# A change to a kernel

A Trainium2 kernel in Tile for eight cores. Each change is traced through the code before it is run; then its result is given, and at the end why.

## The inputs

From the reference program:

~~~python
kernel_name = 'mk_macaron_d2_jaxref_r4_25161d'
~~~

The reference program's inputs, by name, type and shape, before any split over the cores:

~~~text
L0_attn_x: bfloat16 [4, 512, 512]
L0_attn_qkv: bfloat16 [512, 1536]
L0_attn_o_proj: bfloat16 [512, 512]
L0_attn_gamma: bfloat16 [512]
L0_attn_beta: bfloat16 [512]
L0_ffn_W1: bfloat16 [2048, 512]
L0_ffn_W2: bfloat16 [512, 2048]
L0_ffn_W3: bfloat16 [2048, 512]
L1_attn_B: bfloat16 [256, 512]
L1_attn_C: bfloat16 [512, 256]
L1_attn_D: bfloat16 [512]
L1_ffn_gate_w: bfloat16 [1408, 512]
L1_ffn_up_w: bfloat16 [1408, 512]
L1_ffn_down_w: bfloat16 [512, 1408]
L1_ffn_gate_s: bfloat16 [1408]
L1_ffn_up_s: bfloat16 [1408]
L1_ffn_down_s: bfloat16 [512]
~~~

## The kernel

This version passes the check below.

~~~python
import numpy as np
import ml_dtypes
import concourse.bass as bass
from concourse import mybir
from concourse.masks import make_identity
from concourse.replica_groups import get_hbm_peer
BF = mybir.dt.bfloat16
F32 = mybir.dt.float32
ALU = mybir.AluOpType
ACT = mybir.ActivationFunctionType
AX = mybir.AxisListType
P = 128
D = 512
EPS = 1e-5
MASKED = -1e30
ALL = ("core_a", "core_b", "hbm")
GROUPS = [list(range(8))]
def input_shard_spec():
    return {
        "L0_attn_x": (("core_a", "core_b"), None, None),
        "L0_ffn_W1": (ALL, None),
        "L0_ffn_W2": (ALL, None),
        "L0_ffn_W3": (ALL, None),
        "L0_attn_o_proj": (None, "hbm"),
        "L1_attn_B": (ALL, None),
        "L1_attn_C": (ALL, None),
        "L1_ffn_gate_w": (ALL, None),
        "L1_ffn_up_w": (ALL, None),
        "L1_ffn_down_w": (ALL, None),
        "L1_ffn_gate_s": (ALL,),
        "L1_ffn_up_s": (ALL,),
        "L1_ffn_down_s": (ALL,),
    }
def _hadamard(n):
    h = np.ones((1, 1), np.float32)
    while h.shape[0] < n:
        h = np.block([[h, h], [h, -h]])
    return h
def _tables():
    had = _hadamard(P)
    had16 = np.kron(np.eye(8, dtype=np.float32), _hadamard(16))
    const = np.concatenate([had, had16], axis=1).astype(ml_dtypes.bfloat16)
    tri = np.where(np.arange(P)[None, :] <= np.arange(P)[:, None], 0.0, MASKED)
    zero = np.zeros((P, P))
    dead = np.full((P, P), MASKED)
    rows = []
    for h in range(2):
        rows.append(
            np.concatenate(
                [tri, zero if h else dead, zero, tri, zero, dead if h else zero], axis=1
            )
        )
    mask = np.concatenate(rows, axis=0).astype(ml_dtypes.bfloat16)
    return const, mask
def kernel(tc, ins, outs):
    nc = tc.nc
    out = outs[0]
    ins = {k: v[tuple(slice(None) for _ in v.shape)] for k, v in ins.items()}
    const_np, mask_np = _tables()
    const_d = nc.inline_tensor(const_np, name="k_const")
    mask_d = nc.inline_tensor(mask_np, name="k_mask")
    import contextlib
    with contextlib.ExitStack() as es:
        wp = es.enter_context(tc.sbuf_pool(name="wp", bufs=1))
        sp = es.enter_context(tc.sbuf_pool(name="sp", bufs=2))
        ps = es.enter_context(tc.psum_pool(name="ps", bufs=2))
        def psum(tag, shape, dt=F32):
            return ps.tile(shape, dt, name=f"ps_{tag}", tag=tag)
        es.enter_context(tc.manual_schedule())
        ident_t = wp.tile([P, P], BF, name="ident")
        make_identity(nc, ident_t[:])
        ident = ident_t[:]
        w1n = wp.tile([P, 2, D], BF, name="w1n", tag="w1n")
        w3n = wp.tile([P, 2, D], BF, name="w3n", tag="w3n")
        for k in range(2):
            rows = slice(k * P, (k + 1) * P)
            nc.sync.dma_start(out=w1n[:, k, :], in_=ins["L0_ffn_W1"][rows, :])
            nc.scalar.dma_start(out=w3n[:, k, :], in_=ins["L0_ffn_W3"][rows, :])
        const = wp.tile([P, 2 * P], BF, name="const")
        nc.sync.dma_start(out=const[:], in_=const_d[:, :])
        had = const[:, 0:P]
        had16 = const[:, P : 2 * P]
        pid_sc = nc.scalar.partition_id()
        h_sc = nc.scalar.snap(pid_sc % 2)
        x_in = ins["L0_attn_x"]
        xb = [wp.tile([P, D], BF, name=f"xb{t}") for t in range(2)]
        nc.scalar.dma_start(out=xb[0][:], in_=x_in[0, bass.ds(h_sc * P, P), :])
        nc.scalar.dma_start(out=xb[1][:], in_=x_in[0, bass.ds(384 - h_sc * P, P), :])
        half2 = wp.tile([P, 2], F32, name="half2")
        nc.gpsimd.memset(half2[:], -0.5)
        half = half2[:, 0:1]
        srow = wp.tile([16, P], BF, name="srow")
        nc.gpsimd.memset(srow[:], 0.0)
        m13 = [wp.tile([P, 1024], BF, name=f"m13_{k}", tag=f"m13_{k}") for k in range(2)]
        W1a = wp.tile([P, 8, 4, P], BF, name="W1a")
        W3a = wp.tile([P, 8, 4, P], BF, name="W3a")
        W13 = wp.tile([P, 8, 2, 4, P], BF, name="W13")
        m2 = wp.tile([P, 16, 64], BF, name="m2")
        W2g = wp.tile([P, 8, 16, 64], BF, name="W2g")
        NI = 176
        mgu = wp.tile([P, 8, NI], BF, name="mgu")
        GU = wp.tile([P, 8, 8, NI], BF, name="GU")
        NM = 1472
        mm = wp.tile([P, NM], BF, name="mm")
        MM = wp.tile([P, 8, NM], BF, name="MM")
        kvp = [wp.tile([P, 8, P], BF, name=f"kvp{t}") for t in range(2)]
        oall = [wp.tile([P, 8, D], BF, name=f"oall{t}") for t in range(2)]
        shared = [W1a[:], W3a[:], W13[:], W2g[:], GU[:], MM[:]] + [w[:] for w in kvp + oall]
        cc = es.enter_context(tc.collective(replica_groups=GROUPS, shared_outs=shared, sems=15))
        flat = "R p f -> S p R f"
        def gather(i, dst, src, acq):
            inc = cc.remote_dma_broadcast_einops(dst, src, remote_sem=cc.sems[i], repeat=flat)
            cc.wait_inc(cc.sems[i], inc, acquire=[acq])
        qkv = ins["L0_attn_qkv"]
        wqv = wp.tile([P, 3 * D], BF, name="wqv", tag="wqv")
        wo = wp.tile([P, 4, 256], BF, name="wo")
        nc.sync.dma_start(out=srow[0:4, :], in_=ins["L0_attn_gamma"].rearrange("(k p) -> k p", p=P))
        nc.sync.dma_start(out=srow[4:8, :], in_=ins["L0_attn_beta"].rearrange("(k p) -> k p", p=P))
        nc.sync.dma_start(out=srow[12:13, 0:64], in_=ins["L1_ffn_down_s"].unsqueeze(0))
        for w, nm in enumerate(("gate", "up")):
            ss = ins[f"L1_ffn_{nm}_s"].unsqueeze(0)
            nc.sync.dma_start(out=srow[8 + 2 * w : 9 + 2 * w, :], in_=ss[:, 0:P])
            nc.sync.dma_start(out=srow[9 + 2 * w : 10 + 2 * w, 0:48], in_=ss[:, P:NI])
        pid_sp = nc.sync.partition_id()
        h_sp, dk_sp = nc.sync.snap(pid_sp % 2), nc.sync.snap(pid_sp // 2)
        w2n = wp.tile([P, 8, P], BF, name="w2n", tag="w2n")
        wk = wp.tile([P, 2, D], BF, name="wk", tag="wk")
        dnn = wp.tile([64, 1408], BF, name="dnn")
        bn_ = wp.tile([32, D], BF, name="bn_")
        cn_ = wp.tile([64, 256], BF, name="cn_")
        gun = wp.tile([P, 4, D], BF, name="gun")
        mask = wp.tile([P, 768], BF, name="mask")
        dvec = wp.tile([P, D], BF, name="dvec")
        def second_loads():
            nc.gpsimd.memset(w2n[0:1, 0:1, 0:1], 0.0)
            nc.sync.dma_start(
                out=w2n[:], in_=ins["L0_ffn_W2"].flatten().rearrange("(j p l) -> p j l", j=8, p=P)
            )
            nc.sync.dma_start(out=wqv[:], in_=qkv[bass.ds(dk_sp * P, P), :])
            nc.sync.dma_start(out=wo[:], in_=ins["L0_attn_o_proj"].rearrange("(k p) n -> p k n", p=P))
            nc.sync.dma_start(
                out=wk[:], in_=qkv[bass.ds(h_sp * 256, 256), D : 2 * D].rearrange("(k p) n -> p k n", p=P)
            )
            nc.sync.dma_start(out=dnn[:], in_=ins["L1_ffn_down_w"][:, :])
            nc.sync.dma_start(out=bn_[:], in_=ins["L1_attn_B"][:, :])
            nc.sync.dma_start(out=cn_[:], in_=ins["L1_attn_C"][:, :])
        def late_loads():
            nc.gpsimd.memset(mask[0:1, 0:1], 0.0)
            nc.sync.dma_start(out=mask[:], in_=mask_d[bass.ds(h_sp * P, P), :])
            for w, nm in enumerate(("gate", "up")):
                src = ins[f"L1_ffn_{nm}_w"]
                nc.sync.dma_start(out=gun[:, 2 * w, :], in_=src[0:P, :])
                nc.sync.dma_start(out=gun[0:48, 2 * w + 1, :], in_=src[P:NI, :])
            nc.sync.dma_start(out=dvec[:], in_=ins["L1_attn_D"].partition_broadcast(P))
        def half_stats(st, x, h):
            nc.vector.bn_stats(out=st[:, h, :], in_=x[:, h * 256 : (h + 1) * 256])
        def new_stats(t):
            return sp.tile([P, 2, 6], F32, name=f"st{t}")
        def ln_start(st, attn=False):
            mv = sp.tile([P, 2], F32, name="mv")
            nc.vector.bn_aggr(out=mv[:], in_=st[:])
            ve = sp.tile([P, 2], F32, name="ve")
            n = 1
            if attn:
                nc.vector.tensor_scalar(
                    out=ve[:, 0:1], in0=mv[:, 1:2], scalar1=1.0 + EPS, scalar2=EPS * EPS, op0=ALU.mult, op1=ALU.add
                )
                n = 2
            nc.vector.tensor_scalar(
                out=ve[:, n - 1 : n], in0=mv[:, 1:2], scalar1=EPS, scalar2=None, op0=ALU.add
            )
            r = sp.tile([P, 2], F32, name="r")
            nc.gpsimd.tensor_tensor(out=r[:, 0:n], in0=ve[:, 0:n], in1=half2[:, 0:n], op=ALU.pow)
            return mv, r
        def normalize(x, mv, r):
            z = sp.tile([P, D], BF, name="z")
            nc.vector.tensor_scalar(
                out=z[:], in0=x, scalar1=mv[:, 0:1], scalar2=r[:, 0:1], op0=ALU.subtract, op1=ALU.mult
            )
            return z
        def transpose(z):
            pt = psum("tp", [P, 4, P], BF)
            for k in range(4):
                nc.tensor.transpose(pt[:, k, :], z[:, k * P : (k + 1) * P], ident)
            return pt
        def ln_T(x, st, t):
            yield 0, 0, 0
            mv, r = ln_start(st)
            yield 0, 2.1, 0
            z = normalize(x, mv, r)
            yield 0.3, 0.75, 0
            pt = transpose(z)
            zT = sp.tile([P, 4, P], BF, name=f"zT{t}")
            nc.vector.tensor_copy(zT[:], pt[:])
            return z, zT
        def up(zT, nchunk, lhs, t, nb=None, hook=None):
            hid = wp.tile([P, 16, P], BF, name=f"hid{t}", tag=f"hid{t}")
            groups = [(c, min(4, nchunk - c)) for c in range(0, nchunk, 4)]
            order = [(i, w) for i in range(len(groups)) for w in range(2)]
            if nb:
                order[0:4] = [(0, 0), (1, 0), (0, 1), (1, 1)]
            s = {}
            lat = 0.6
            for i, w in order:
                c0, n = groups[i]
                yield n * 0.265, lat, nb[w if i < 2 else 2] if nb else 0
                lat = 0
                dst = psum("gu"[w], [P, 4, P])
                for j in range(n):
                    for k in range(4):
                        nc.tensor.matmul(
                            dst[:, j, :], lhsT=lhs(c0 + j, w, k), rhs=zT[:, k, :],
                            start=k == 0, stop=k == 3,
                        )
                if w == 0:
                    s[i] = sp.tile([P, 4, P], BF, name=f"s{t}")
                    nc.scalar.activation(s[i][:, 0:n, :], dst[:, 0:n, :], ACT.Silu)
                    continue
                nc.vector.tensor_tensor(
                    out=hid[:, c0 : c0 + n, :], in0=s[i][:, 0:n, :], in1=dst[:, 0:n, :], op=ALU.mult
                )
                if hook:
                    hook(i)
            return hid
        def ffn(x, zT, which, stage, t, nb=None, last=False, hook=None):
            n = 16 if which == 0 else 11
            lhs, rhs = (lhs0, rhs0) if which == 0 else (lhs1, rhs1)
            hid = yield from up(zT, n, lhs, t, nb, hook)
            y = sp.tile([P, D], BF if last else F32, name=f"x{stage}_{t}", tag=f"xl{t}" if last else f"x{t}")
            for h in range(2):
                cols = slice(h * 256, (h + 1) * 256)
                for c0 in range(0, n, 8):
                    m = min(8, n - c0)
                    yield m * 0.132, 0, nb[3] if nb else 0
                    if c0 == 0:
                        acc = psum("acc", [P, 256])
                    for c in range(c0, c0 + m):
                        nc.tensor.matmul(
                            acc[:], lhsT=hid[:, c, :], rhs=rhs(c, h), start=c == 0, stop=c == n - 1
                        )
                nc.vector.tensor_tensor(out=y[:, cols], in0=acc[:], in1=x[:, cols], op=ALU.add)
                if last:
                    yield from store(y, t, h)
                else:
                    if h == 0:
                        st = new_stats(t)
                    half_stats(st, y, h)
            return None if last else (y[:], st)
        scal = wp.tile([P, 16], F32, name="scal")
        gus = scal[:, 8:12].rearrange("p (w q) -> p w q", w=2)
        dns = scal[0:64, 12:13]
        def prep():
            for hk in range(2):
                yield 0.9, 0, 0
                pt = psum("tp", [P, 8, P], BF)
                for w, src in enumerate((w1n, w3n)):
                    for dk in range(4):
                        nc.tensor.transpose(
                            pt[:, w * 4 + dk, :], src[:, hk, dk * P : (dk + 1) * P], ident
                        )
                nc.vector.tensor_copy(m13[hk][:, 0:512], pt[:, 0:4, :].rearrange("p a b -> p (a b)"))
                nc.scalar.copy(m13[hk][:, 512:1024], pt[:, 4:8, :].rearrange("p a b -> p (a b)"))
                if hk == 0:
                    for w, wt in enumerate((W1a, W3a)):
                        gather(
                            (0, 13)[w], wt[:].rearrange("p r b c -> p r (b c)"),
                            m13[0][:, 512 * w : 512 * w + 512], wt[:],
                        )
                    second_loads()
            fqv = wp.tile([P, 8, P], BF, name="fqv")
            fk = wp.tile([P, 4, 2, P], BF, name="fk")
            yield 0, 0, T_G1
            gather(1, W13[:].rearrange("p r a b c -> p r (a b c)"), m13[1][:], W13[:])
            yield 0.9, 0, T_WQV
            pt = psum("tp", [P, 8, P], BF)
            for j in range(4):
                nc.tensor.transpose(pt[:, j, :], wqv[:, j * P : (j + 1) * P], ident)
                nc.tensor.transpose(pt[:, 4 + j, :], wqv[:, 2 * D + j * P : 2 * D + (j + 1) * P], ident)
            nc.vector.tensor_copy(fqv[:], pt[:])
            yield 0.8, 0, T_W2N
            t1 = wp.tile([P, 8, P], BF, name="t1", tag="t1")
            for hf in range(2):
                pt = psum("acc", [P, 4, P])
                for j in range(4):
                    nc.tensor.matmul(
                        pt[:, j, :], lhsT=w2n[:, hf * 4 + j, :], rhs=had16, start=True, stop=True
                    )
                (nc.vector.tensor_copy if hf else nc.scalar.copy)(t1[:, hf * 4 : hf * 4 + 4, :], pt[:])
            yield 0.8, 0.7, 0
            w2scale = 0.5 / float(np.sqrt(2048.0))
            for hf in range(2):
                pt = psum("acc", [P, 4, 8, 16])
                nc.tensor.matmul(
                    pt[:].rearrange("p j d c -> p (j d c)"),
                    lhsT=had,
                    rhs=t1[:, hf * 4 : hf * 4 + 4, :].rearrange("p j k -> p (j k)"),
                    start=True,
                    stop=True,
                )
                dst = m2[:, :, hf * 32 : (hf + 1) * 32].rearrange("p c (j d) -> p j d c", j=4)
                for j in range(4):
                    if j % 2:
                        nc.vector.tensor_scalar(
                            out=dst[:, j], in0=pt[:, j], scalar1=w2scale, scalar2=None, op0=ALU.mult
                        )
                    else:
                        nc.scalar.mul(dst[:, j], pt[:, j], w2scale)
            gather(2, W2g[:].rearrange("p r c d -> p r (c d)"), m2[:].rearrange("p c d -> p (c d)"), W2g[:])
            yield 0.8, 0, T_WK
            pt = psum("tp", [P, 4, 2, P], BF)
            for j in range(4):
                for e in range(2):
                    nc.tensor.transpose(pt[:, j, e, :], wk[:, e, j * P : (j + 1) * P], ident)
            nc.vector.tensor_copy(fk[:], pt[:])
            yield 0.9, 0.7, 0
            pt = psum("acc", [P, 2, 256])
            for j in range(4):
                nc.tensor.matmul(
                    pt[:, 0, :], lhsT=fqv[:, j, :], rhs=fk[:, j].rearrange("p e n -> p (e n)"),
                    start=j == 0, stop=j == 3,
                )
            for j in range(4):
                nc.tensor.matmul(pt[:, 1, :], lhsT=fqv[:, 4 + j, :], rhs=wo[:, j, :], start=j == 0, stop=j == 3)
            nc.scalar.copy(mm[:, 960:NM], pt[:].rearrange("p a b -> p (a b)"))
            yield 0.05, 0, T_SROW
            pt = psum("tp", [P, 16], BF)
            nc.tensor.transpose(pt[:], srow[:], ident[0:16, 0:16])
            nc.vector.tensor_copy(scal[:], pt[:])
            yield 0.8, 0.5, T_DN
            dsc = wp.tile([64, 1408], BF, name="dsc", tag="wqv")
            dview = dnn[:].rearrange("p (r i) -> p r i", r=8)
            dns2 = wp.tile([64, 1], F32, name="dns2")
            nc.vector.tensor_scalar(out=dns2[:], in0=dns, scalar1=0.5, scalar2=None, op0=ALU.mult)
            nc.vector.tensor_scalar(
                out=dsc[:, 0:1024].rearrange("p (r i) -> p r i", r=8), in0=dview[:, :, 0:P],
                scalar1=dns2[:], scalar2=None, op0=ALU.mult,
            )
            nc.vector.tensor_scalar(
                out=dsc[:, 1024:1408].rearrange("p (r i) -> p r i", r=8), in0=dview[:, :, P:NI],
                scalar1=dns2[:], scalar2=None, op0=ALU.mult,
            )
            pt = psum("tp", [P, 11, 64], BF)
            for k in range(11):
                nc.tensor.transpose(pt[:, k, :], dsc[:, k * P : (k + 1) * P], ident[0:64, 0:64])
            nc.vector.tensor_copy(mm[:, 0:704], pt[:].rearrange("p a b -> p (a b)"))
            pt = psum("tp", [P, 256], BF)
            for k in range(4):
                nc.tensor.transpose(
                    pt[:, k * 32 : (k + 1) * 32], bn_[:, k * P : (k + 1) * P], ident[0:32, 0:32]
                )
            for k in range(2):
                nc.tensor.transpose(
                    pt[:, 128 + k * 64 : 192 + k * 64], cn_[:, k * P : (k + 1) * P], ident[0:64, 0:64]
                )
            nc.vector.tensor_copy(mm[:, 704:960], pt[:])
            gather(3, MM[:], mm[:], MM[:])
            late_loads()
            yield 0, 0, T_GU
            for w in range(2):
                for q, n in ((0, P), (1, 48)):
                    nc.vector.tensor_scalar(
                        out=gun[0:n, 2 * w + q, :], in0=gun[0:n, 2 * w + q, :],
                        scalar1=gus[0:n, w, q : q + 1], scalar2=None, op0=ALU.mult,
                    )
            yield 0, 1.3, 0
            for w in range(2):
                for q, n in ((0, P), (1, 48)):
                    yield 0.25, 0, 0
                    pt = psum("tp", [P, 4, P], BF)
                    for dk in range(4):
                        nc.tensor.transpose(
                            pt[:, dk, 0:n], gun[0:n, 2 * w + q, dk * P : (dk + 1) * P], ident[0:n, 0:n]
                        )
                    (nc.vector.tensor_copy if q else nc.scalar.copy)(
                        mgu[:, 4 * w : 4 * w + 4, q * P : q * P + n], pt[:, :, 0:n]
                    )
            yield 0, 0, 0
            gather(4, GU[:].rearrange("p r k i -> p r (k i)"), mgu[:].rearrange("p k i -> p (k i)"), GU[:])
        DN = MM[:, :, 0:704].rearrange("p r (k d) -> p k r d", k=11)
        BT = MM[:, :, 704:832].rearrange("p r (k n) -> p k r n", k=4)
        CT = MM[:, :, 832:960].rearrange("p r (k d) -> p k r d", k=2)
        BTc = wp.tile([P, 4, 8, 32], BF, name="BTc", tag="wk")
        BTf = BTc[:].rearrange("p k r n -> p k (r n)")
        GT = wp.tile([P, 8, 8, 48], BF, name="GT")
        GTf = GT[:].rearrange("p k r i -> p k (r i)")
        def a_lhs(k, m):
            return MM[:, 2 * k + m // 2, 960 + (m % 2) * P : 1088 + (m % 2) * P]
        def m_rhs(k):
            return MM[:, 2 * k : 2 * k + 2, 1216:NM]
        def lhs0(c, w, k):
            if c < 8:
                return (W1a, W3a)[w][:, c, k, :]
            return W13[:, c - 8, w, k, :]
        def rhs0(c, h):
            return W2g[:, 4 * h : 4 * h + 4, 2 * (c % 8) + c // 8, :]
        def lhs1(c, w, k):
            if c < 8:
                return GU[:, c, 4 * w + k, 0:P]
            return GTf[:, 4 * w + k, (c - 8) * P : (c - 7) * P]
        def rhs1(c, h):
            return DN[:, c, 4 * h : 4 * h + 4]
        kv = [wp.tile([P, 8, P], BF, name=f"kv{t}", tag=("w2n", "t1")[t]) for t in range(2)]
        def exchange(t):
            for arm in tc.SwitchCoreId([mybir.EngineType.Pool], n=128):
                peer = get_hbm_peer(arm.pa)
                for i in range(2):
                    cols = slice(4 * i, 4 * i + 4)
                    cc.remote_dma(
                        kvp[t][:, cols], kv[t][:, cols], remote_sem=cc.sems[5 + 3 * t + i], pid=peer.peer_pid,
                        routing_id=peer.peer_routing_id, dma_engine_mask=peer.peer_dma_mask,
                        local_sem=cc.sems[7 + 3 * t],
                    )
                cc.wait_inc(cc.sems[7 + 3 * t], 32, acquire_for_writing=[kv[t][:]], block_collective=True)
            for i in range(2):
                cc.wait_inc(
                    cc.sems[5 + 3 * t + i], 16, acquire=[kvp[t][:, 4 * i : 4 * i + 4]], expected_ns=2500
                )
        def attn(x, st, t):
            yield 0, 0, 0
            mv, r = ln_start(st, attn=True)
            yield 0, 2.1, 0
            z = normalize(x, mv, r)
            yield 0.3, 0.75, T_MM
            pt = transpose(z)
            for k in range(4):
                if k % 2:
                    nc.scalar.activation(
                        kv[t][:, k, :], pt[:, k, :], ACT.Identity, bias=scal[:, 4 + k : 5 + k],
                        scale=scal[:, k : k + 1],
                    )
                else:
                    nc.vector.tensor_scalar(
                        out=kv[t][:, k, :], in0=pt[:, k, :], scalar1=scal[:, k : k + 1],
                        scalar2=scal[:, 4 + k : 5 + k], op0=ALU.mult, op1=ALU.add,
                    )
            yield 1.05, 0.8, 0
            pq = psum("g", [P, 4, P])
            for m in range(4):
                for k in range(4):
                    nc.tensor.matmul(
                        pq[:, m, :], lhsT=a_lhs(k, m), rhs=kv[t][:, k, :], start=k == 0, stop=k == 3
                    )
            q = sp.tile([P, 4, P], BF, name="qT")
            nc.vector.tensor_scalar(
                out=q[:], in0=pq[:], scalar1=1.0 / float(np.sqrt(512.0)), scalar2=None, op0=ALU.mult
            )
            yield 1.05, 0, 0
            pv = psum("u", [P, D])
            for k in range(4):
                nc.tensor.matmul(pv[:], lhsT=kv[t][:, k, :], rhs=m_rhs(k), start=k == 0, stop=k == 3)
            nc.scalar.copy(kv[t][:, 4:8, :].rearrange("p a b -> p (a b)"), pv[:])
            exchange(t)
            z1 = sp.tile([P, D], F32, name="z1", tag="tmpf")
            nc.vector.tensor_scalar(
                out=z1[:], in0=x, scalar1=mv[:, 0:1], scalar2=r[:, 1:2], op0=ALU.subtract, op1=ALU.mult
            )
            xz = wp.tile([P, D], F32, name=f"xz{t}", tag=("w1n", "w3n")[t])
            nc.gpsimd.tensor_tensor(out=xz[:], in0=x, in1=z1[:], op=ALU.add)
            keys = [kv[0], kvp[0]] if t == 0 else [kv[0], kv[1], kvp[0], kvp[1]]
            nk = len(keys)
            mk = mask[:, 0:256] if t == 0 else mask[:, 256:768]
            sps = psum("u", [P, 4, P])
            for i, kt in enumerate(keys):
                yield 0.27, 0, 0
                for k in range(4):
                    nc.tensor.matmul(
                        sps[:, i, :], lhsT=q[:, k, :], rhs=kt[:, k, :], start=k == 0, stop=k == 3
                    )
            sm = sp.tile([P, 4, P], F32, name="sm", tag="tmpf")
            nc.vector.tensor_tensor(
                out=sm[:, 0:nk, :], in0=sps[:, 0:nk, :],
                in1=mk.rearrange("p (a b) -> p a b", b=P), op=ALU.add,
            )
            nm = sp.tile([P, 1], F32, name="nm")
            nc.vector.reduce_max(
                out=nm[:], in_=sm[:, 0:nk, :].rearrange("p a b -> p (a b)"), axis=AX.X, negate=True
            )
            yield 0, 1.3, 0
            pr = sp.tile([P, 4, P], BF, name="pr")
            rsum = sp.tile([P, 1], F32, name="rsum")
            nc.scalar.activation(pr[:, 0:nk, :], sm[:, 0:nk, :], ACT.Exp, bias=nm[:], accum_out=rsum[:])
            yield nk * 0.07, 0.8, 0
            ppt = psum("tp", [P, 4, P], BF)
            for i in range(nk):
                nc.tensor.transpose(ppt[:, i, :], pr[:, i, :], ident)
            prT = sp.tile([P, 4, P], BF, name="prT")
            nc.vector.tensor_copy(prT[:, 0:nk, :], ppt[:, 0:nk, :])
            rinv = sp.tile([P, 1], F32, name="rinv")
            nc.vector.reciprocal(out=rinv[:], in_=rsum[:])
            y = sp.tile([P, D], F32, name=f"x2_{t}", tag=f"x{t}")
            lat = 0.6
            for h in range(2):
                cols = slice(h * 256, (h + 1) * 256)
                yield nk * 0.13, lat, 0
                lat = 0
                acc = psum("acc", [P, 256])
                for i, kt in enumerate(keys):
                    nc.tensor.matmul(
                        acc[:], lhsT=prT[:, i, :],
                        rhs=kt[:, 4 + 2 * h : 6 + 2 * h, :].rearrange("p a b -> p (a b)"),
                        start=i == 0, stop=i == nk - 1,
                    )
                nc.vector.scalar_tensor_tensor(
                    out=y[:, cols], in0=acc[:], scalar=rinv[:], in1=xz[:, cols], op0=ALU.mult, op1=ALU.add
                )
                if h == 0:
                    st = new_stats(t)
                half_stats(st, y, h)
            return y[:], st
        def ssm(x, st, t):
            z, zT = yield from ln_T(x, st, t)
            dz = sp.tile([P, D], F32, name="dz", tag="tmpf")
            nc.gpsimd.tensor_tensor(out=dz[:], in0=z[:], in1=dvec[:], op=ALU.mult)
            xd = wp.tile([P, D], F32, name="xd", tag=("w1n", "w3n")[t])
            nc.gpsimd.tensor_tensor(out=xd[:], in0=dz[:], in1=x, op=ALU.add)
            yield 0.53, 0.6, 0
            pst = psum("g", [P, 4, P])
            for m in range(2):
                for k in range(4):
                    nc.tensor.matmul(
                        pst[:, m, :], lhsT=BTf[:, k, m * P : (m + 1) * P], rhs=zT[:, k, :],
                        start=k == 0, stop=k == 3,
                    )
            stt = sp.tile([P, 2, P], BF, name="stt")
            nc.scalar.activation(stt[:], pst[:, 0:2, :], ACT.Tanh)
            y = sp.tile([P, D], F32, name=f"x5_{t}", tag=f"x{t}")
            lat = 0.5
            for h in range(2):
                cols = slice(h * 256, (h + 1) * 256)
                yield 0.27, lat, 0
                lat = 0
                acc = psum("acc", [P, 256])
                for m in range(2):
                    nc.tensor.matmul(
                        acc[:], lhsT=stt[:, m, :], rhs=CT[:, m, 4 * h : 4 * h + 4], start=m == 0, stop=m == 1
                    )
                nc.vector.tensor_tensor(out=y[:, cols], in0=acc[:], in1=xd[:, cols], op=ALU.add)
                if h == 0:
                    st = new_stats(t)
                half_stats(st, y, h)
            return y[:], st
        def store(y, t, h):
            yield 0, 0, 0
            if t == 0 and h == 0:
                return
            if t == 0:
                inc = cc.remote_dma_broadcast_einops(oall[t][:], y[:], remote_sem=cc.sems[14], repeat=flat)
                cc.wait_inc(cc.sems[14], inc, acquire=[oall[t][:]])
                parts = [(0, 512)]
            else:
                cols = slice(h * 256, (h + 1) * 256)
                dst = oall[t][:, :, cols]
                sem = cc.sems[11 + h]
                inc = cc.remote_dma_broadcast_einops(dst, y[:, cols], remote_sem=sem, repeat=flat)
                cc.wait_inc(sem, inc, acquire=[dst])
                parts = [(h * 256, 256)]
            for c, n in parts:
                for hh in range(2):
                    row = hh * P if t == 0 else 384 - hh * P
                    nc.sync.dma_start(
                        out=out[:, row : row + P, c : c + n].rearrange("b p d -> p b d"),
                        in_=oall[t][:, :, c : c + n].rearrange("p (b h) d -> p h b d", h=2)[:, hh],
                    )
        T_H, T_W2, T_MM = (16.8, 19.8, 28.3), 34.2, 43.5
        T_G1, T_WQV, T_W2N, T_WK, T_SROW, T_DN, T_GU = 16.5, 23.5, 22.0, 25.3, 25.4, 25.5, 47.5
        def regroup(i):
            if i == 0:
                nc.vector.tensor_copy(BTc[:], BT)
            for w in range(2 * i, 2 * i + 2):
                nc.vector.tensor_copy(GT[:, w], GU[:, :, w, P:NI])
        def stream(t):
            x = xb[t][:]
            yield 0, 0, 13.0
            st = new_stats(t)
            for h in range(2):
                half_stats(st, x, h)
            _, zT = yield from ln_T(x, st, t)
            x, st = yield from ffn(x, zT, 0, 1, t, nb=T_H + (T_W2,))
            x, st = yield from attn(x, st, t)
            _, zT = yield from ln_T(x, st, t)
            x, st = yield from ffn(x, zT, 0, 3, t, hook=regroup if t == 0 else None)
            _, zT = yield from ln_T(x, st, t)
            x, st = yield from ffn(x, zT, 1, 4, t)
            x, st = yield from ssm(x, st, t)
            _, zT = yield from ln_T(x, st, t)
            yield from ffn(x, zT, 1, 6, t, last=True)
        now, last = 11.5, None
        live = [[g, next(g), now, 0, i] for i, g in enumerate((prep(), stream(0), stream(1)))]
        while live:
            now = max(now, min(max(w[2] + w[1][1], w[1][2]) for w in live))
            ready = [w for w in live if max(w[2] + w[1][1], w[1][2]) <= now]
            w = min(ready, key=lambda w: (w[1][0] > 0.9, w[4] != last and now > T_MM, w[4]))
            now += w[1][0]
            w[2] = now
            if w[1][0] > 0.5:
                last = w[4]
            try:
                w[1] = next(w[0])
            except StopIteration:
                live.remove(w)
~~~

## The check

Each version is built for the chip and then run in the instruction-level simulator with its race detector on. The run must end, and the outputs must be finite and agree with the reference within bounds. A version can fail by a data race, a semaphore race, a deadlock, NaN or inf, wrong values, a read of memory that it has not written, or a refusal by the build. The simulator fills memory that was never written with NaN and refuses most reads of bytes that still belong to an earlier tile. Tile gives a tile its slot at its first write; tiles of one tag take their slots in the order in which the code first writes them, while other ready work may be reordered; a deadlock over slots is found when the kernel is built.

## Change 1, to the kernel above

~~~diff
--- before.py
+++ after.py
@@ -72,20 +72,20 @@
         ident = ident_t[:]
         w1n = wp.tile([P, 2, D], BF, name="w1n", tag="w1n")
         w3n = wp.tile([P, 2, D], BF, name="w3n", tag="w3n")
-        for k in range(2):
-            rows = slice(k * P, (k + 1) * P)
-            nc.sync.dma_start(out=w1n[:, k, :], in_=ins["L0_ffn_W1"][rows, :])
-            nc.scalar.dma_start(out=w3n[:, k, :], in_=ins["L0_ffn_W3"][rows, :])
         const = wp.tile([P, 2 * P], BF, name="const")
-        nc.sync.dma_start(out=const[:], in_=const_d[:, :])
         had = const[:, 0:P]
         had16 = const[:, P : 2 * P]
-        pid_sc = nc.scalar.partition_id()
-        h_sc = nc.scalar.snap(pid_sc % 2)
         x_in = ins["L0_attn_x"]
         xb = [wp.tile([P, D], BF, name=f"xb{t}") for t in range(2)]
-        nc.scalar.dma_start(out=xb[0][:], in_=x_in[0, bass.ds(h_sc * P, P), :])
-        nc.scalar.dma_start(out=xb[1][:], in_=x_in[0, bass.ds(384 - h_sc * P, P), :])
+        nc.sync.dma_start(out=w1n[:, 0, :], in_=ins["L0_ffn_W1"][0:P, :])
+        nc.scalar.dma_start(out=w3n[:, 0, :], in_=ins["L0_ffn_W3"][0:P, :])
+        nc.scalar.dma_start(out=w1n[:, 1, :], in_=ins["L0_ffn_W1"][P : 2 * P, :])
+        pid_sp = nc.sync.partition_id()
+        h_sp, dk_sp = nc.sync.snap(pid_sp % 2), nc.sync.snap(pid_sp // 2)
+        nc.sync.dma_start(out=xb[0][:], in_=x_in[0, bass.ds(h_sp * P, P), :])
+        nc.sync.dma_start(out=xb[1][:], in_=x_in[0, bass.ds(384 - h_sp * P, P), :])
+        nc.scalar.dma_start(out=w3n[:, 1, :], in_=ins["L0_ffn_W3"][P : 2 * P, :])
+        nc.scalar.dma_start(out=const[:], in_=const_d[:, :])
         half2 = wp.tile([P, 2], F32, name="half2")
         nc.gpsimd.memset(half2[:], -0.5)
         half = half2[:, 0:1]
@@ -121,8 +121,6 @@
             ss = ins[f"L1_ffn_{nm}_s"].unsqueeze(0)
             nc.sync.dma_start(out=srow[8 + 2 * w : 9 + 2 * w, :], in_=ss[:, 0:P])
             nc.sync.dma_start(out=srow[9 + 2 * w : 10 + 2 * w, 0:48], in_=ss[:, P:NI])
-        pid_sp = nc.sync.partition_id()
-        h_sp, dk_sp = nc.sync.snap(pid_sp % 2), nc.sync.snap(pid_sp // 2)
         w2n = wp.tile([P, 8, P], BF, name="w2n", tag="w2n")
         wk = wp.tile([P, 2, D], BF, name="wk", tag="wk")
         dnn = wp.tile([64, 1408], BF, name="dnn")
@@ -271,12 +269,6 @@
             fk = wp.tile([P, 4, 2, P], BF, name="fk")
             yield 0, 0, T_G1
             gather(1, W13[:].rearrange("p r a b c -> p r (a b c)"), m13[1][:], W13[:])
-            yield 0.9, 0, T_WQV
-            pt = psum("tp", [P, 8, P], BF)
-            for j in range(4):
-                nc.tensor.transpose(pt[:, j, :], wqv[:, j * P : (j + 1) * P], ident)
-                nc.tensor.transpose(pt[:, 4 + j, :], wqv[:, 2 * D + j * P : 2 * D + (j + 1) * P], ident)
-            nc.vector.tensor_copy(fqv[:], pt[:])
             yield 0.8, 0, T_W2N
             t1 = wp.tile([P, 8, P], BF, name="t1", tag="t1")
             for hf in range(2):
@@ -306,6 +298,12 @@
                     else:
                         nc.scalar.mul(dst[:, j], pt[:, j], w2scale)
             gather(2, W2g[:].rearrange("p r c d -> p r (c d)"), m2[:].rearrange("p c d -> p (c d)"), W2g[:])
+            yield 0.9, 0, T_WQV
+            pt = psum("tp", [P, 8, P], BF)
+            for j in range(4):
+                nc.tensor.transpose(pt[:, j, :], wqv[:, j * P : (j + 1) * P], ident)
+                nc.tensor.transpose(pt[:, 4 + j, :], wqv[:, 2 * D + j * P : 2 * D + (j + 1) * P], ident)
+            nc.vector.tensor_copy(fqv[:], pt[:])
             yield 0.8, 0, T_WK
             pt = psum("tp", [P, 4, 2, P], BF)
             for j in range(4):
@@ -374,8 +372,6 @@
                     (nc.vector.tensor_copy if q else nc.scalar.copy)(
                         mgu[:, 4 * w : 4 * w + 4, q * P : q * P + n], pt[:, :, 0:n]
                     )
-            yield 0, 0, 0
-            gather(4, GU[:].rearrange("p r k i -> p r (k i)"), mgu[:].rearrange("p k i -> p (k i)"), GU[:])
         DN = MM[:, :, 0:704].rearrange("p r (k d) -> p k r d", k=11)
         BT = MM[:, :, 704:832].rearrange("p r (k n) -> p k r n", k=4)
         CT = MM[:, :, 832:960].rearrange("p r (k d) -> p k r d", k=2)
@@ -406,15 +402,15 @@
                 for i in range(2):
                     cols = slice(4 * i, 4 * i + 4)
                     cc.remote_dma(
-                        kvp[t][:, cols], kv[t][:, cols], remote_sem=cc.sems[5 + 3 * t + i], pid=peer.peer_pid,
+                        kvp[t][:, cols], kv[t][:, cols], remote_sem=cc.sems[5 + 2 * t + i], pid=peer.peer_pid,
                         routing_id=peer.peer_routing_id, dma_engine_mask=peer.peer_dma_mask,
-                        local_sem=cc.sems[7 + 3 * t],
-                    )
-                cc.wait_inc(cc.sems[7 + 3 * t], 32, acquire_for_writing=[kv[t][:]], block_collective=True)
+                    )
             for i in range(2):
                 cc.wait_inc(
-                    cc.sems[5 + 3 * t + i], 16, acquire=[kvp[t][:, 4 * i : 4 * i + 4]], expected_ns=2500
-                )
+                    cc.sems[5 + 2 * t + i], 16, acquire=[kvp[t][:, 4 * i : 4 * i + 4]], expected_ns=2500
+                )
+            if t == 1:
+                gather(4, GU[:].rearrange("p r k i -> p r (k i)"), mgu[:].rearrange("p k i -> p (k i)"), GU[:])
         def attn(x, st, t):
             yield 0, 0, 0
             mv, r = ln_start(st, attn=True)
@@ -433,7 +429,7 @@
                         out=kv[t][:, k, :], in0=pt[:, k, :], scalar1=scal[:, k : k + 1],
                         scalar2=scal[:, 4 + k : 5 + k], op0=ALU.mult, op1=ALU.add,
                     )
-            yield 1.05, 0.8, 0
+            yield 0.9, 0.8, 0
             pq = psum("g", [P, 4, P])
             for m in range(4):
                 for k in range(4):
@@ -444,7 +440,7 @@
             nc.vector.tensor_scalar(
                 out=q[:], in0=pq[:], scalar1=1.0 / float(np.sqrt(512.0)), scalar2=None, op0=ALU.mult
             )
-            yield 1.05, 0, 0
+            yield 0.9, 0, 0
             pv = psum("u", [P, D])
             for k in range(4):
                 nc.tensor.matmul(pv[:], lhsT=kv[t][:, k, :], rhs=m_rhs(k), start=k == 0, stop=k == 3)
@@ -561,8 +557,8 @@
                         out=out[:, row : row + P, c : c + n].rearrange("b p d -> p b d"),
                         in_=oall[t][:, :, c : c + n].rearrange("p (b h) d -> p h b d", h=2)[:, hh],
                     )
-        T_H, T_W2, T_MM = (16.8, 19.8, 28.3), 34.2, 43.5
-        T_G1, T_WQV, T_W2N, T_WK, T_SROW, T_DN, T_GU = 16.5, 23.5, 22.0, 25.3, 25.4, 25.5, 47.5
+        T_H, T_W2, T_MM = (17.0, 20.0, 28.8), 37.0, 45.3
+        T_G1, T_W2N, T_WQV, T_WK, T_SROW, T_DN, T_GU = 16.5, 21.8, 23.5, 30.2, 30.3, 30.9, 55.0
         def regroup(i):
             if i == 0:
                 nc.vector.tensor_copy(BTc[:], BT)
~~~

### Trace

1. Diff in order.
 - Head loads: `w1n`, `w3n`, `xb`, `const` are redistributed over the sync and scalar queues. `h_sc` becomes `h_sp`, defined earlier.
 - The later `pid_sp`/`h_sp`/`dk_sp` lines go away.
 - `prep`: the `fqv` block (tag `tp`) moves after `gather(2, ...)`.
 - `prep` tail: `gather(4, ...)` and its yield are removed.
 - `exchange`: semaphores become `5 + 2 * t + i`; `local_sem` and the `acquire_for_writing` wait go away; `gather(4, ...)` is added under `if t == 1`.
 - `attn`: two yields go from 1.05 to 0.9.
 - Time constants change, among them `T_GU` 47.5 to 55.0 and `T_MM` 43.5 to 45.3.

2. Head loads. `w1n[:, 0]`, `w1n[:, 1]`, `w3n[:, 0]`, `w3n[:, 1]`, both `xb` tiles and `const` are each still loaded once, whole. For `h_sp` 0 and 1 the `xb[1]` row start is 384 or 256, as before. `h_sc` has no other use. `dk_sp` and `h_sp` are defined before `second_loads` and `late_loads` run. All of these are plain copies without a cast, which SP and ACT may issue. Nothing is lost here.

3. Moved `fqv` block. It reads `wqv`, loaded in `second_loads()` (called in the `hk == 0` trip), and writes `fqv`, first read in the `pt[:, 0, :]` matmuls after the `fk` copy. `dsc` takes the tag `wqv` only later. The `t1` block between does not touch `wqv`. Order kept.

4. Semaphores. Exchange 0 uses 5 and 6, exchange 1 uses 7 and 8. Gathers use 0, 13, 1, 2, 3, 4; the stores use 14, 11, 12. Old local indices 7 and 10 are gone, so 7 and 8 have one purpose each, and 15 covers all.

5. Removed wait: may `kv[t]` be rewritten while the remote DMA still reads it? `kv[t]` columns 0:4 and 4:8 are written before `exchange(t)`; afterwards the code only has it as `lhsT`/`rhs`. No later tile takes tags `w2n` or `t1`. No rewrite exists. Whether `remote_dma` accepts no `local_sem` is not printed.

6. Moved gather 4: is `mgu` written before `exchange(1)` is traced? Its only writers are the copies `mgu[:, 4 * w : 4 * w + 4, q * P : q * P + n]` at the end of `prep`, behind `yield 0, 0, T_GU`, `yield 0, 1.3, 0` and four `yield 0.25, 0, 0`. Before, the gather followed them in the same generator. Now the two generators are joined only by the `live` loop, which is plain Python on constants and must be run by hand. Streams are p (index 0), s0 (1), s1 (2); `manual_schedule()` is active.

7. Start. p runs its two 0.9 steps, now 13.3, then waits for 16.5. s0 and s1 do statistics at 13.3, normalize at 15.4, transpose at 16.15 (now 16.45, then 16.75). p does gather 1 at 16.75, then waits for 21.8.
 s0 `up` groups (1.06 each): start 17.05, now 18.11, 19.17; the next needs 20.0. s1 takes one, 20.23. s0 two, 22.35; the next needs 28.8. p 0.8, 23.15, ready again 23.85. s1 one, 24.21. p 0.8, 25.01 with gather 2; p 0.9 (`0.9 > 0.9` is false), 25.91; waits for 30.2. s1 two, 28.03.

8. Middle. At 28.8 s0 takes two groups, 30.92. p 0.8, 31.72. s0 one, 32.78. p 0.9 and 0.05, 33.73, ready at 34.23. s0 its last, 34.79. p 0.8, 35.59: gather 3 and `late_loads()`; p now waits for `T_GU` = 55.0. s1 two groups, 37.71. s0 four down steps of 1.056, 41.93; `ln_start` of `attn(0)`, ready 44.03. s1 its last two groups, 44.05. s0 normalizes, next at 45.3. s1 two down steps, 46.16.

9. Attention 0. s0 0.3, 46.46, ready 47.26. s1 third down step, 47.52. s0 two 0.9 steps (now preferred over 1.056), 49.32, `exchange(0)`; two key steps of 0.27, 49.86. s1 fourth down step, 50.92, which sets `last` to 2; `ln_start` of `attn(1)`, ready 53.02. s0: 51.16 exp, 52.10, 52.96, 53.22; none of these costs exceeds 0.5, so `last` stays 2.

10. Attention 1. At 53.22 s1 normalizes, ready 53.97; s0 does `ln_start`, ready 55.32. s1 0.3 at 53.97, now 54.27, ready 55.07. At 55.0 p scales `gun` and yields `0, 1.3, 0`: ready only at 56.3. At 55.07 s1 runs the `pq` step, 55.97. At 55.97 the ready ones are s1 (second 0.9, key False, False, 2) and s0 (key False, True, 1). s1 is picked: it traces `pv`, then `exchange(1)`, including `gather(4, ...)`.

11. State at that moment: p has not passed `yield 0, 1.3, 0`. Not one of the four copies into `mgu` has been traced; with four 0.25 steps still to come, p cannot finish before 57.3. Does tie order matter? If s0 went first it costs 0, so s1 still runs at 55.97 while p is not ready. The broadcast therefore reads all of `mgu[:]`, a tile with no write in front of it and hence no slot yet. Dependencies follow traced order, so the later copies cannot feed this gather.

12. Is there another writer that fills `mgu` early? A memset such as those given to `srow`, `w2n` and `mask` does not exist for it. The suspicion stands.

13. The fault in step 11 comes from constants, so it is the same on every core and schedule. It comes before any effect on `GU`, whose stale contents would otherwise feed `regroup` and `lhs1`. The other hunks close. The forecast is a refused read of never-written memory at the source of gather 4.

Verdict before the run: it reads memory that it has not written, or goes out of bounds (chance of passing: 4 in 100).

### Result

The version read memory that it had not written, or went out of bounds.

~~~text
concourse.bass_interp.WorkerFailure: Worker process crashed during simulation: 3 (exit code 1), 4 (exit code 1), 5 (exit code 1), 6 (exit code 1), 7 (exit code 1)
Worker 3 raised RuntimeError: Attempt to read data for sbuf tensor mgu_135 (id: 21) accessed memory that's uninitialized
(The other workers' errors are in this exception's `raised`, and on stderr.)
~~~

## Trying a fix

Step 11 already found it: worker 3's `mgu_135` (id 21) is the source of `gather(4, ...)`, traced in `exchange(1)` before any `mgu` copy. The gather has to follow those copies in program order, which the end of `prep` guarantees whatever the time constants are.

~~~diff
--- before.py
+++ after.py
@@ -373,4 +373,6 @@
                         mgu[:, 4 * w : 4 * w + 4, q * P : q * P + n], pt[:, :, 0:n]
                     )
+            yield 0, 0, 0
+            gather(4, GU[:].rearrange("p r k i -> p r (k i)"), mgu[:].rearrange("p k i -> p (k i)"), GU[:])
         DN = MM[:, :, 0:704].rearrange("p r (k d) -> p k r d", k=11)
         BT = MM[:, :, 704:832].rearrange("p r (k n) -> p k r n", k=4)
@@ -410,6 +412,4 @@
                     cc.sems[5 + 2 * t + i], 16, acquire=[kvp[t][:, 4 * i : 4 * i + 4]], expected_ns=2500
                 )
-            if t == 1:
-                gather(4, GU[:].rearrange("p r k i -> p r (k i)"), mgu[:].rearrange("p k i -> p (k i)"), GU[:])
         def attn(x, st, t):
             yield 0, 0, 0
~~~

`exchange(1)` is traced at 56.87 and four key steps reach 57.95. There `prep` wins the tie over stream 0, finishes its copies and sends gather 4 at 58.95, still behind the exchange and before `regroup` reads `GU`. No other step moves and no space is added. The remaining risk is a race hidden so far, above all from the exchange without `local_sem`; nothing rewrites `kv`, so a pass is likely. Chance of passing: 85 in 100.

The patched version passed the check.

The run confirms that the copies now precede the gather; the patched version was not run on a chip. The patch cures the fault by taking back one move of the change and adds no wait. It gives up the place inside `exchange(1)`: staying behind that exchange now rests on the time constants, as staying ahead of `regroup` in stream 0 did already. The recount gives 56.87 and 58.95. The other hunks passed together; none was tested alone.

## Why change 1 failed

Dependencies follow the traced order, so a send waits only for writes of its source traced before it. Under `manual_schedule()` the `live` loop sets that order between generators; within one generator the order of the code sets it. Before the change the gather stood behind the four copies in `prep`, and that protected it.

A chip would be harmed too. Each core would push whatever bytes `mgu` held into every `GU`, since nothing makes the send wait for the copies of the real weights.

The trace in hindsight. Steps 6 to 11 decided it, and their times hold on a recount.

The build finished, and the message names a placed sbuf tensor with uninitialized bytes.

The result settles step 12: no other writer had filled `mgu` by then. Step 5 left open whether `remote_dma` accepts no `local_sem`. The patched version keeps that call without one and passes, so the build and the simulator accept it. No second fault showed.

To carry over. When a send moves from the generator that fills its source into another generator under a manual schedule, run the scheduling loop with its constants and check that every write whose data the send must carry is traced before the send.
